# A change to a kernel

A Trainium2 kernel in raw Bass. Each change is traced through the code before it is run; then its result is given, and at the end why.

## The inputs

The reference program's inputs, by name, type and shape:

~~~text
L0_attn_x: float32 [8, 1024, 128]
L0_attn_ln_w: float32 [128]
L0_attn_ln_b: float32 [128]
L0_attn_in_proj_w: float32 [128, 800]
L0_attn_conv_w: float32 [512, 4]
L0_attn_conv_b: float32 [512]
L0_attn_dt_bias: float32 [32]
L0_attn_A_log: float32 [32]
L0_attn_D_skip: float32 [32]
L0_attn_rms_w: float32 [256]
L0_attn_out_proj_w: float32 [256, 128]
L0_attn_mlp_w1: float32 [128, 512]
L0_attn_mlp_b1: float32 [512]
L0_attn_mlp_w2: float32 [512, 128]
L0_attn_mlp_b2: float32 [128]
L0_ffn_Wr: float32 [128, 8]
L0_ffn_br: float32 [8]
L0_ffn_W1: float32 [8, 128, 512]
L0_ffn_b1: float32 [8, 512]
L0_ffn_W2: float32 [8, 512, 128]
L0_ffn_b2: float32 [8, 128]
~~~

## The kernel

This version passes the check below. Parts that the changes do not touch are left out, as marked.

~~~python
from contextlib import ExitStack
import concourse.bass as bass
from concourse import mybir
F32 = mybir.dt.float32
BF16 = mybir.dt.bfloat16
I32 = mybir.dt.int32
U32 = mybir.dt.uint32
ALU = mybir.AluOpType
ACT = mybir.ActivationFunctionType
AX = mybir.AxisListType
P = 128
SEQS, LEN, D = 8, 1024, 128
# ... lines 13 to 15 left out
HEADS, HD, INNER, STATE = 32, 8, 256, 128
TAPS = 4
HALO = TAPS - 1
# ... lines 19 to 35 left out
def need(eng, sem, t, back=0):
    value = t + 1 - back
    if not isinstance(value, int) or value > 0:
        eng.wait_ge(sem, value)
carrier = [None]
def need_apart(eng, sem, t, back=0):
    need(eng, sem, t, back)
    if not isinstance(t, int):
        eng.sem_inc(carrier[0], 1)
def skewed(eng, steps, unroll, head, stages):
    def at(i, which):
        for lag, stage in stages:
            t = i - lag
            if which is None:
                if 0 <= t < steps:
                    stage(t, t % unroll)
            else:
                stage(t, (which - lag) % unroll)
# ... lines 54 to 60 left out
def build(nc, x, ln_w, ln_b, in_proj_w, conv_w, conv_b, dt_bias, A_log, D_skip, rms_w, out_proj_w,
# ... lines 62 to 65 left out
    with ExitStack() as ctx:
        ctx.enter_context(nc.allow_non_contiguous_dma(reason="columns of a few hundred biases, one element a partition"))
# ... lines 68 to 71 left out
        def sem(name):
            s = nc.alloc_semaphore(name=name)
            stage_sems.append(s)
            return s
# ... lines 76 to 95 left out
        tap_w = sb("tap_w", [P, 4, TAPS])
# ... lines 97 to 125 left out
        with ExitStack() as st:
            st.callback(stage_over)
            def sbt(name, shape, dt=F32):
                return st.enter_context(nc.sbuf_tensor(name, shape, dt))
# ... lines 130 to 154 left out
            s_x = [sem(f"n_x{g}") for g in range(STEPS)]
            (loaded, s_first, s_zrow, s_mask, s_ident, s_ones, s_masks, s_eps, s_stat, s_agg, s_root, s_sc, s_sh, s_hna, s_hc, s_hnp,
             s_turn, s_aff, s_halo, s_raw, s_raws, s_back, s_rawr, s_min, s_exp, s_ln, s_a, s_neg, s_dt, s_da, s_pc, s_post, s_pre,
             s_pg, s_gap, s_fin, s_all, s_fold) = (
                 sem("n_" + n) for n in (
# ... lines 160 to 171 left out
            def _(sp):
                for g in range(STEPS):
                    sp.dma_start(xall[:, group(g), :], x_v[g]).then_inc(s_x[g], 16)
                loads = [(wo[:, :, :], out_proj_w.rearrange("(c p) d -> p c d", p=P)),
                         (rmsw[:, :], rms_w.rearrange("(c p) -> p c", p=P)),
                         (w_in[:, :], in_proj_w[:, INNER:INNER + CONV]),
                         (tap_w[:, :, :], conv_w.rearrange("(m p) k -> p m k", p=P)),
# ... lines 179 to 254 left out
            def _(pe):
# ... lines 256 to 272 left out
                def back(q):
                    need(pe, s_raws, q)
                    need(pe, s_rawr, q, 1)
                    by_tile = pX[:, :].rearrange("p (c j h) -> p j c h", c=4, h=HEADS)
                    for j in range(4):
                        i = pe.transpose(by_tile[:, j], raws[:, q % 2, P * j:P * (j + 1)], ident[:, :])
# ... lines 279 to 327 left out
            def _(a):
# ... lines 329 to 338 left out
                def root(g):
                    need(a, s_agg, g)
                    a.activation(sd2[:, group(g)], mv[:, group(g), 1], ACT.Sqrt, bias=eps2[:, 0:1], scale=1.0 + EPS).then_inc(s_root, 1)
                def apply(g):
                    need(a, s_sh, g)
                    need(a, s_turn, g, 2)
                    for b in range(ONACT):
                        t = SEQS * g + b
                        i = a.activation(hn[:, g % 2, b, :], xall[:, t, :], ACT.Identity, bias=shift2[:, t:t + 1], scale=scale2[:, t:t + 1])
                    i.then_inc(s_hna, 1)
                def affine(g):
                    need(a, s_turn, g)
                    for h in range(2):
                        t = SEQS * g + 4 * h
                        i = a.activation(xT[:, t:t + 4, HALO:XBLK], pT[g % 2][:, h, :].rearrange("p (t c) -> p t c", c=P),
                                         ACT.Identity, bias=lnb[:, 0:1], scale=lnw[:, 0:1])
                    i.then_inc(s_aff, 1)
                def kept(q):
                    need(a, s_raw, q)
                    need(a, s_back, q, 2)
                    a.activation(raws[:, q % 2, :], pR[:, :], ACT.Copy).then_inc(s_raws, 1)
# ... lines 360 to 365 left out
                def powers(q):
                    need(a, s_pc, q)
                    a.activation(flat(pre, q), pC[q], ACT.Exp, scale=-1.0).then_inc(s_pre, 1)
# ... lines 369 to 399 left out
            def _(v):
                def statistics(g):
                    v.wait_ge(s_x[g], 16)
                    for b in range(SEQS):
                        i = v.bn_stats(stats[:, SEQS * g + b, :], xall[:, SEQS * g + b, :])
                    i.then_inc(s_stat, 1)
                def moments(g):
                    need(v, s_stat, g)
                    for b in range(SEQS):
                        i = v.bn_aggr(mv[:, SEQS * g + b, :], stats[:, SEQS * g + b, :])
                    i.then_inc(s_agg, 1)
                def invert(g):
                    need(v, s_root, g)
                    v.reciprocal(scale2[:, group(g)], sd2[:, group(g)]).then_inc(s_sc, 1)
                def shift(g):
                    need(v, s_sc, g)
                    need(v, s_agg, g)
                    v.scalar_tensor_tensor(out=shift2[:, group(g)], in0=mv[:, group(g), 0], scalar=-1.0, in1=scale2[:, group(g)],
                                           op0=ALU.mult, op1=ALU.mult).then_inc(s_sh, 1)
                def biased(q):
                    need(v, s_back, q)
                    v.tensor_tensor(dt[:, QT * q:QT * (q + 1), :], pX[:, :].rearrange("p (b h) -> p b h", h=HEADS),
                                    dtb[:, :].unsqueeze(1).broadcast_to([P, QT, HEADS]), ALU.add).then_inc(s_rawr, 1)
                def lesser(q):
                    need(v, s_rawr, q)
                    v.scalar_tensor_tensor(out=flat(work, q), in0=flat(dt, q), scalar=-1.0, in1=flat(dt, q),
                                           op0=ALU.mult, op1=ALU.min).then_inc(s_min, 1)
                def decay(q):
                    need(v, s_ln, q)
                    v.scalar_tensor_tensor(out=flat(dt, q), in0=flat(dt, q), scalar=0.0, in1=flat(work, q),
                                           op0=ALU.max, op1=ALU.add).then_inc(s_dt, 1)
                    need(v, s_dt, q)
                    v.tensor_tensor(da[:, QT * q:QT * (q + 1), :], dt[:, QT * q:QT * (q + 1), :],
                                    aneg[:, :].unsqueeze(1).broadcast_to([P, QT, HEADS]), ALU.mult).then_inc(s_da, 1)
                def weighted(q):
                    need(v, s_pre, q)
                    v.tensor_tensor(flat(pre, q), flat(pre, q), flat(dt, q), ALU.mult).then_inc(s_fin, 1)
                for g in range(STEPS):
                    statistics(g)
                    if g >= 1:
                        invert(g - 1)
                    moments(g)
                    if g >= 1:
                        shift(g - 1)
                    if g == 6:
                        v.wait_ge(s_first, 16 * FIRST)
                        biased(0)
                    if g == 7:
                        lesser(0)
                invert(STEPS - 1)
                shift(STEPS - 1)
                biased(1)
                lesser(1)
                v.tensor_copy(mean[:, :], mv[:, :, 0]).then_inc(s_all, 1)
                need(v, s_root, STEPS)
                v.reciprocal(rstd[:, :], sd1[:, :]).then_inc(s_all, 1)
                v.wait_ge(s_a, 1)
                v.tensor_scalar(aneg[:, :], expa[:, :], -1.0, None, ALU.mult).then_inc(s_neg, 1)
                biased(2)
                lesser(2)
                v.wait_ge(loaded, 16 * LOADS)
                for c in range(2):
                    v.tensor_scalar(w_out[:, c, :], wo[:, c, :], rmsw[:, c:c + 1], None, ALU.mult).then_inc(s_fold, 1)
                v.wait_ge(s_neg, 1)
                biased(3)
                lesser(3)
                for q in range(QUARTERS):
                    decay(q)
                for q in range(QUARTERS):
                    weighted(q)
        with ExitStack() as st:
            st.callback(stage_over)
            G2 = 2
            PAIRS = TILES // G2
            W = G2 * P
            WI = G2 * INNER
            BACK = SEQS // G2
            def sbt(name, shape, dt=F32):
                return st.enter_context(nc.sbuf_tensor(name, shape, dt))
            def pst(name, shape=[P, 512]):
# ... lines 480 to 485 stand in the diff
            xa = sbt("s_xa", [P, 3, WI])
            dx = sbt("s_dx", [P, 4, WI])
            gm = sbt("s_gm", [P, 3, W])
            state = sbt("s_state", [P, SEQS, INNER])
            sa = sbt("s_sa", [P, 3, WI])
            sB = sbt("s_sb", [P, 2, WI])
            y1 = sbt("s_y1", [P, 2, WI])
            y2 = sbt("s_y2", [P, WI])
            zs = sbt("s_zs", [P, 2, WI])
            yg = sbt("s_yg", [P, 2, WI])
            sq = sbt("s_sq", [P, G2, INNER])
            yt = sbt("s_yt", [P, 2, WI])
            extremes = sbt("s_extremes", [P, 8])
            extreme = sbt("s_extreme", [P, 2])
            farther = sbt("s_farther", [P, 1])
            inverse = sbt("s_inverse", [P, 1])
            farthest = sbt("s_farthest", [P, 1])
            pU = [pst("s_pU0"), pst("s_pU1")]
            pS = [pst("s_pSa"), pst("s_pSb")]
            pTr, pG, pY, pO = (pst("s_" + n) for n in ("pTr", "pG", "pY", "pO"))
            (s_z0, s_ptx, s_ptb, s_xt, s_bt, s_bs, s_cs, s_pg, s_gm, s_xa, s_dx, s_ps, s_sa, s_ua, s_sb, s_st, s_py, s_y1,
             s_y2, s_pz, s_zs, s_yg, s_sq, s_pyt, s_yt, s_po, s_o) = (sem("s_" + n) for n in (
                 "zero", "ptx", "ptb", "xt", "bt", "bs", "cs", "pg", "gm", "xa", "dx", "ps", "sa", "ua", "sb", "st", "py", "y1",
# ... lines 509 to 514 stand in the diff
            def staged(stages):
                for i in range(PAIRS + max(lag for lag, _ in stages)):
                    for lag, stage in stages:
                        if 0 <= i - lag < PAIRS:
                            stage(i - lag)
            def heads(ap):
                return ap.rearrange("p (h c) -> p h c", c=HD)
            def spread(f, p):
                return f[:, G2 * p:G2 * (p + 1), :].rearrange("p t h -> p (t h)").unsqueeze(2).broadcast_to([P, G2 * HEADS, HD])
            def columns(m):
                return pU[m % 2][:, 0:G2 * XBLK].rearrange("p (t c) -> p t c", c=XBLK)
            def by_tile(ap):
                return ap.rearrange("p (t c) -> p t c", t=G2)
            def mine(p):
                q = G2 * (p % BACK)
                return state[:, q:q + G2, :].rearrange("p t c -> p (t c)")
            @block.sync
            def _(sp):
                sp.dma_start(x_first[:, :, :], x.rearrange("b (s p) d -> s p b d", p=P)[0]).then_inc(s_xf, 16)
            @block.gpsimd
            def _(g):
                def carry_a(p):
                    need(g, s_py, p, 3)
                    need(g, s_ua, p, 3)
                    need(g, s_st, p, BACK)
                    g.tensor_tensor(heads(sa[:, p % 3, :]), heads(mine(p)), spread(gapA, p), ALU.mult).then_inc(s_sa, 1)
                def scale(p):
                    need(g, s_xt, p)
                    need(g, s_py, p, 3)
                    g.tensor_tensor(heads(xa[:, p % 3, :]), heads(xt[:, p % 2, :]), spread(pre, p), ALU.mult).then_inc(s_xa, 1)
                def skip(p):
                    need(g, s_y2, p, 4)
                    g.tensor_tensor(dx[:, p % 4, :].rearrange("p (t h c) -> p t h c", t=G2, c=HD),
                                    xt[:, p % 2, :].rearrange("p (t h c) -> p t h c", t=G2, c=HD),
                                    dskip[:, :].unsqueeze(1).unsqueeze(3).broadcast_to([P, G2, HEADS, HD]), ALU.mult).then_inc(s_dx, 1)
                def gated(p):
                    need(g, s_y1, p)
                    need(g, s_dx, p)
                    need(g, s_yg, p, 1)
                    g.tensor_tensor(y2[:, :], y1[:, p % 2, :], dx[:, p % 4, :], ALU.add).then_inc(s_y2, 1)
                    need(g, s_y2, p)
                    need(g, s_zs, p)
                    need(g, s_sq, G2 * p + 1, 2 * G2)
                    need(g, s_pyt, p, 2)
                    g.tensor_tensor(yg[:, p % 2, :], y2[:, :], zs[:, p % 2, :], ALU.mult).then_inc(s_yg, 1)
                g.tensor_tensor(mr[:, :], mean[:, :], rstd[:, :], ALU.mult).then_inc(s_mr, 1)
# ... lines 561 to 567 stand in the diff
                    def stage(p):
                        if m < 2:
                            need(pe, s_tap[3][m + 2], p, 1)
                        else:
                            need(pe, s_tap[3][m - 2], p)
                        pe.matmul(pU[m % 2][:, 0:G2 * XBLK], w_in[:, P * m:P * (m + 1)],
                                  xT[:, G2 * p:G2 * (p + 1), :].rearrange("p t c -> p (t c)"), start=True, stop=True).then_inc(s_u[m], 1)
                    return stage
                def turn_x(p):
                    need(pe, s_bt, p, 1)
                    need(pe, s_tap[3][0], p)
                    need(pe, s_tap[3][1], p)
                    for t in range(G2):
                        for m in range(2):
                            i = pe.transpose(pTr[:, INNER * t + P * m:INNER * t + P * (m + 1)], cv[:, p % 2, m, P * t:P * (t + 1)], ident[:, :])
                    i.then_inc(s_ptx, 1)
                def turn_b(p):
                    need(pe, s_xt, p)
                    need(pe, s_tap[3][2], p)
                    for t in range(G2):
                        i = pe.transpose(pTr[:, P * t:P * (t + 1)], cv[:, p % 2, 2, P * t:P * (t + 1)], ident[:, :])
                    i.then_inc(s_ptb, 1)
                def gram(p):
                    need(pe, s_bs, p)
                    need(pe, s_cs, p)
                    need(pe, s_zs, p, 2)
                    for t in range(G2):
                        r = slice(P * t, P * (t + 1))
                        i = pe.matmul(pG[:, r], bs[:, p % 2, r], cs[:, p % 3, r], start=True, stop=True)
                    i.then_inc(s_pg, 1)
                def project_z(p):
                    need(pe, s_gm, p + 1 if p + 1 < PAIRS else p)
                    for t in range(G2):
                        i = pe.matmul(pG[:, INNER * t:INNER * (t + 1)], xT[:, G2 * p + t, HALO:XBLK], w_z[:, :], start=True, stop=True)
                    i.then_inc(s_pz, 1)
                def states(p):
                    need(pe, s_bt, p)
                    need(pe, s_xa, p)
                    need(pe, s_st, p, 1)
                    for t in range(G2):
                        for c in range(2):
                            r = slice(CHUNK * c, CHUNK * (c + 1))
                            i = pe.matmul(pS[c][:, INNER * t:INNER * (t + 1)], bt[r, p % 2, P * t:P * (t + 1)],
                                          xa[r, p % 3, INNER * t:INNER * (t + 1)], start=True, stop=True)
                    i.then_inc(s_ps, 1)
                def outputs(p):
                    need(pe, s_gm, p)
                    need(pe, s_y1, p, 1)
                    for t in range(G2):
                        n = slice(INNER * t, INNER * (t + 1))
                        pe.matmul(pY[:, n], gm[:, p % 3, P * t:P * (t + 1)], xa[:, p % 3, n], start=(t == 0), stop=False,
                                  skip_group_check=True)
                    need(pe, s_sa, p)
                    need(pe, s_sb, p)
                    for t in range(G2):
                        n = slice(INNER * t, INNER * (t + 1))
                        for c, carried in enumerate((sa[:, p % 3, n], sB[:, p % 2, n])):
                            r = slice(CHUNK * c, CHUNK * (c + 1))
                            i = pe.matmul(pY[r, n], cs[:, p % 3, P * t + CHUNK * c:P * t + CHUNK * (c + 1)], carried, start=False, stop=True,
                                          skip_group_check=True)
                    i.then_inc(s_py, 1)
                def turn_out(p):
                    need(pe, s_yg, p)
                    need(pe, s_o, p, 1)
                    for c in range(2 * G2):
                        i = pe.transpose(pO[:, P * c:P * (c + 1)], yg[:, p % 2, P * c:P * (c + 1)], ident[:, :])
                    i.then_inc(s_pyt, 1)
                def out_project(p):
                    need(pe, s_yt, p)
                    for t in range(G2):
                        for c in range(2):
                            r = INNER * t + P * c
                            i = pe.matmul(pO[:, P * t:P * (t + 1)], yt[:, p % 2, r:r + P], w_out[:, c, :], start=(c == 0), stop=(c == 1))
                    i.then_inc(s_po, 1)
                staged([(0, project(0)), (0, project(1)), (3, outputs), (1, gram), (1, turn_x), (0, project(2)), (0, project(3)),
                        (2, states), (1, turn_b), (4, turn_out), (2, project_z), (4, out_project)])
                pe.wait_ge(s_all, 1)
                need(pe, s_bt, PAIRS - 1)
                pe.transpose(pTr[0:1, 0:P], farther[:, :], ident[:, :]).then_inc(s_row, 1)
            @block.scalar
            def _(a):
                def first_tap(m):
                    def stage(p):
                        if m < 2:
                            need(a, s_ptx, p, 2)
                        elif m == 2:
                            need(a, s_ptb, p, 2)
                            need(a, s_bs, p, 2)
                        else:
                            need(a, s_cs, p, 2)
                        need(a, s_u[m], p)
# ... lines 659 to 664 stand in the diff
                    a.activation(bs[:, p % 2, :], cv[:, p % 2, 2, :], ACT.Silu).then_inc(s_bs, 1)
                def silu_c(p):
                    need(a, s_tap[3][3], p)
                    need(a, s_py, p, 3)
                    a.activation(cs[:, p % 3, :], cv[:, p % 2, 3, :], ACT.Silu).then_inc(s_cs, 1)
                def silu_x(p):
                    need(a, s_ptx, p)
                    need(a, s_xa, p, 2)
                    need(a, s_dx, p, 2)
                    a.activation(xt[:, p % 2, :], pTr[:, 0:WI], ACT.Silu).then_inc(s_xt, 1)
                def silu_bt(p):
                    need(a, s_ptb, p)
                    need(a, s_ps, p, 2)
                    a.activation(bt[:, p % 2, :], pTr[:, 0:W], ACT.Silu).then_inc(s_bt, 1)
                def silu_z(p):
                    need(a, s_pz, p)
                    need(a, s_yg, p, 2)
                    a.activation(zs[:, p % 2, :], pG[:, 0:WI], ACT.Silu).then_inc(s_zs, 1)
                def turned(p):
                    need(a, s_pyt, p)
                    need(a, s_po, p, 2)
                    a.activation(yt[:, p % 2, :], pO[:, 0:WI], ACT.Copy).then_inc(s_yt, 1)
                def squares(p):
                    for t in range(G2):
                        need(a, s_sq, G2 * p + t, G2)
                        a.activation(sq[:, t, :], yg[:, p % 2, INNER * t:INNER * (t + 1)], ACT.Square,
                                     accum_out=ssq[:, G2 * p + t:G2 * p + t + 1]).then_inc(s_sq, 1)
                def projected(p):
                    need(a, s_po, p)
                    if p == 0:
                        a.wait_ge(spilled, 32)
                    a.activation(proj[:, G2 * p:G2 * (p + 1), :].rearrange("p t d -> p (t d)"), pO[:, 0:W], ACT.Copy).then_inc(s_o, 1)
                def residual_first(p):
                    q = p - PAIRS + FRONT
                    if q < 0:
                        return
                    if q == 0:
                        a.wait_ge(s_xf, 16)
                        a.wait_ge(s_mm, 1)
                    for i in range(2):
# ... lines 705 to 716 stand in the diff
                                                       scalar=tap_w[:, m, tap:tap + 1], in1=by_tile(cv[:, p % 2, m, :]),
                                                       op0=ALU.mult, op1=ALU.add).then_inc(s_tap[tap][m], 1)
                    return stage
                def mask(p):
                    need(v, s_pg, p)
                    need(v, s_py, p, 3)
                    v.tensor_tensor(by_tile(gm[:, p % 3, :]), by_tile(pG[:, 0:W]), causal[:, :].unsqueeze(1).broadcast_to([P, G2, P]),
                                    ALU.mult).then_inc(s_gm, 1)
                def add_a(p):
                    need(v, s_ps, p)
                    need(v, s_sa, p)
                    v.tensor_tensor(pS[0][:, 0:WI], sa[:, p % 3, :], pS[0][:, 0:WI], ALU.add).then_inc(s_ua, 1)
                def carry_b(p):
                    need(v, s_ua, p)
                    need(v, s_py, p, 2)
                    v.tensor_tensor(heads(sB[:, p % 2, :]), heads(pS[0][:, 0:WI]), spread(gapB, p), ALU.mult).then_inc(s_sb, 1)
                def add_b(p):
                    need(v, s_sb, p)
                    v.tensor_tensor(mine(p), sB[:, p % 2, :], pS[1][:, 0:WI], ALU.add).then_inc(s_st, 1)
                def scaled(p):
                    need(v, s_py, p)
                    need(v, s_y2, p, 2)
                    v.tensor_tensor(heads(y1[:, p % 2, :]), heads(pY[:, 0:WI]), spread(post, p), ALU.mult).then_inc(s_y1, 1)
                def extremes_of(p):
                    if 4 <= p < 12:
                        k = p - 4
                        part = post[:, TILES // 4 * (k // 2):TILES // 4 * (k // 2 + 1), :].rearrange("p t h -> p (t h)")
                        v.tensor_reduce(extremes[:, 4 * (k % 2) + k // 2:4 * (k % 2) + k // 2 + 1], part, AX.X,
                                        ALU.min if k % 2 else ALU.max).then_inc(s_far, 1)
                    if p == 14:
                        v.wait_ge(s_far, 8)
                        v.tensor_reduce(extreme[:, 0:1], extremes[:, 0:4], AX.X, ALU.max).then_inc(s_ext, 1)
                        v.tensor_reduce(extreme[:, 1:2], extremes[:, 4:8], AX.X, ALU.min).then_inc(s_ext, 1)
                    if p == 15:
                        v.wait_ge(s_ext, 2)
                        v.reciprocal(inverse[:, :], extreme[:, 1:2]).then_inc(s_inv, 1)
                    if p == 16:
                        v.wait_ge(s_inv, 1)
                        v.tensor_tensor(farther[:, :], inverse[:, :], extreme[:, 0:1], ALU.max).then_inc(s_all, 1)
                v.memset(state[:, :, :], 0.0).then_inc(s_z0, 1)
                v.wait_ge(s_z0, 1)
                staged([(0, extremes_of), (0, taps(0)), (1, mask), (3, scaled), (0, taps(2)), (2, add_a), (2, carry_b), (2, add_b)])
                v.wait_ge(s_row, 1)
                v.tensor_reduce(farthest[0:1, :], pTr[0:1, 0:P], AX.X, ALU.max).then_inc(s_all, 1)
                v.wait_ge(s_all, 2)
                v.tensor_scalar(steep[0:1, :], farthest[0:1, :], STEEP, None, ALU.is_gt).then_inc(s_all, 1)
        is_steep = nc.values_load(steep[0:1, 0:1], min_val=0, max_val=1,
                                  skip_runtime_bounds_check_because="a comparison wrote it")
        with nc.If(is_steep > 0):
            with ExitStack() as st:
                st.callback(stage_over)
                def sbt(name, shape, dt=F32):
                    return st.enter_context(nc.sbuf_tensor(name, shape, dt))
                def pst(name, shape=[P, 512]):
                    return st.enter_context(nc.psum_tensor(name, shape, F32))
                dts, das = pre, post
                upto = sbt("g_upto", [P, P])
                after = sbt("g_after", [P, P])
                cv = sbt("g_cv", [P, 4, P])
                xs, bs, cs, bt, ud, ed, wt = (sbt("g_" + n, [P, P]) for n in ("xs", "bs", "cs", "bt", "ud", "ed", "wt"))
                gram_ = sbt("g_gram", [P, P])
                xt, zs, xd, xr, dx, y0, y1, y2, yg, sq, yt = (sbt("g_" + n, [P, INNER]) for n in (
                    "xt", "zs", "xd", "xr", "dx", "y0", "y1", "y2", "yg", "sq", "yt"))
                da_t, e_upto, e_after, e_all = (sbt("g_" + n, [P, HEADS]) for n in ("da", "eupto", "eafter", "eall"))
                state = sbt("g_state", [P, SEQS, INNER])
                decayed = sbt("g_decayed", [P, INNER])
                pU = [pst("g_pU0"), pst("g_pU1")]
                pTr, pG, pD, pY, pS, pO = (pst("g_" + n) for n in ("pTr", "pG", "pD", "pY", "pS", "pO"))
                (s_masks, s_const, s_done, s_u, s_tap, s_xs, s_b, s_c, s_z, s_pz, s_ptr, s_xt, s_bt, s_da, s_sums, s_exp, s_pg,
                 s_g, s_xd, s_xr, s_dx, s_ud, s_pd, s_ed, s_w, s_py, s_pi, s_ps, s_dec, s_ya, s_yb, s_yc, s_yg, s_pyt, s_yt,
                 s_po) = (sem("g_" + n) for n in (
                     "masks", "const", "done", "u", "tap", "xs", "b", "c", "z", "pz", "ptr", "xt", "bt", "da", "sums", "exp", "pg",
                     "g", "xd", "xr", "dx", "ud", "pd", "ed", "w", "py", "pi", "ps", "dec", "ya", "yb", "yc", "yg", "pyt", "yt",
                     "po"))
                s_dts = sem("g_dts")
                block = st.enter_context(nc.Block())
                def flat1(ap):
                    return ap.rearrange("p a c -> p (a c)")
                def heads(ap):
                    return ap.rearrange("p (h c) -> p h c", c=HD)
                def over_channels(f):
# ... lines 798 to 815 left out
                def _(pe):
                    pe.wait_ge(s_masks, 4)
                    with pe.Fori(0, TILES) as t:
# ... lines 819 to 823 left out
                        i.then_inc(s_u, 1)
                        need(pe, s_xs, t)
                        pe.matmul(pG[:, P:P + INNER], xs[:, :], w_z[:, :], start=True, stop=True).then_inc(s_pz, 1)
                        pe.wait_ge(s_tap, 4 * t + 4)
                        for m in range(3):
                            i = pe.transpose(pTr[:, P * m:P * (m + 1)], cv[:, m, :], ident[:, :])
# ... lines 830 to 861 left out
                def _(a):
                    with a.Fori(0, TILES) as t:
                        need(a, s_u, t)
                        for m in range(4):
                            i = a.activation(cv[:, m, :], pU[m // 2][:, XBLK * (m % 2):XBLK * (m % 2) + P], ACT.Identity,
                                             bias=tap_b[:, m:m + 1], scale=tap_w[:, m, 0:1])
                        i.then_inc(s_tap, 1)
# ... lines 869 to 873 left out
                        a.activation(bs[:, :], cv[:, 2, :], ACT.Silu).then_inc(s_b, 1)
                        a.activation(cs[:, :], cv[:, 3, :], ACT.Silu).then_inc(s_c, 1)
# ... lines 876 to 884 left out
                        a.activation(yt[:, :], pO[:, 0:2 * P], ACT.Copy).then_inc(s_yt, 1)
                        a.activation(sq[:, :], yg[:, :], ACT.Square, accum_out=ssq[:, bass.ds(t, 1)]).then_inc(s_done, 1)
                        need(a, s_po, t)
                        a.activation(at_tile(proj, t), pO[:, 2 * P:3 * P], ACT.Copy).then_inc(s_done, 1)
                @block.vector
                def _(v):
# ... lines 891 to 895 left out
                    with v.Fori(0, TILES) as t:
                        need(v, s_u, t)
                        v.tensor_copy(xs[:, :], xT[:, bass.ds(t, 1), HALO:XBLK].rearrange("p a c -> p (a c)")).then_inc(s_xs, 1)
                        v.tensor_copy(da_t[:, :], at_tile(das, t)).then_inc(s_da, 1)
                        for tap in range(1, TAPS):
                            v.wait_ge(s_tap, 4 * t + tap)
                            for m in range(4):
                                c0 = XBLK * (m % 2) + tap
                                i = v.scalar_tensor_tensor(out=cv[:, m, :], in0=pU[m // 2][:, c0:c0 + P], scalar=tap_w[:, m, tap:tap + 1],
                                                           in1=cv[:, m, :], op0=ALU.mult, op1=ALU.add)
                            i.then_inc(s_tap, 1)
# ... lines 907 to 933 left out
        with ExitStack() as st:
# ... lines 935 to 937 left out
            def sbt(name, shape, dt=F32):
                return st.enter_context(nc.sbuf_tensor(name, shape, dt))
# ... lines 940 to 958 left out
            s_x = [sem(f"m_x{k}") for k in range(2)]
            (s_r, s_res, s_h0, s_h0b, s_pT, s_hT, s_ph, s_h1a, s_h1b, s_pm, s_at, s_un, s_x1, s_xl, s_keep, s_px, s_xlT, s_pl,
             s_lg, s_hn) = (sem("m_" + n) for n in (
                 "r", "res", "h0", "h0b", "pT", "hT", "ph", "h1a", "h1b", "pm", "at", "un", "xone", "xl", "keep", "px",
                 "xlT", "pl", "lg", "hn"))
            s_ph2 = sem("m_ph2")
            s_extra2 = sem("m_extra2")
            s_st = [sem(f"m_st{i}") for i in range(3)]
            s_var = [sem(f"m_var{i}") for i in range(3)]
            s_sd = [sem(f"m_sd{i}") for i in range(3)]
            s_rs = [sem(f"m_rs{i}") for i in range(3)]
# ... lines 970 to 998 left out
            def _(a):
                def root(n):
                    def stage(g, m):
                        k = m % NB
                        need(a, s_var[n], g)
                        need(a, s_rs[n], g, NB)
                        a.activation(sd[:, n, k], mv[:, n, k, :, 1], ACT.Sqrt, bias=eps[:, 0:1]).then_inc(s_sd[n], 1)
                    return stage
                def centre_x(g, m):
# ... lines 1008 to 1011 left out
                    for i in range(G):
                        t = bass.ds(G * g + i, 1)
                        ins = a.activation(res[:, m % NB, i, :], rows[:, t, 0:D].rearrange("p a d -> p (a d)"), ACT.Identity, bias=minus_m[:, t], scale=rstd[:, t])
                    ins.then_inc(s_res, 1)
                def turned(g, m):
                    need(a, s_pT, g)
                    need(a, s_ph, g, NB)
                    a.activation(hT[:, m % NB, :], pT[:, 0:N], ACT.Identity, bias=lnb[:, 0:1], scale=lnw[:, 0:1]).then_inc(s_hT, 1)
# ... lines 1020 to 1027 left out
                def turned_xl(g, m):
                    need(a, s_px, g)
                    need(a, s_pl, g, NB)
                    a.activation(xlT[:, m % NB, :], pX[:, 0:N], ACT.Copy).then_inc(s_xlT, 1)
                a.activation(sd_y[:, :], ssq[:, :], ACT.Sqrt, bias=eps[:, 0:1], scale=1.0 / INNER).then_inc(s_extra2, 1)
                skewed8(a, [(0, centre_x), (1, root(0)), (7, root(1)), (10, root(2)), (3, turned), (12, turned_xl), (4, relus)])
            @block.vector
            def _(v):
                def x1_of(g):
                    return lambda i: x1[:, bass.ds(G * g + i, 1), :].rearrange("p a d -> p (a d)")
                def statistics(n, of):
                    def stage(g, m):
                        need(v, s_rs[n], g, NB)
                        need(v, (s_h0, s_at, s_x1)[n], g)
                        for i in range(G):
                            ins = v.bn_stats(stats[:, n, m % NB, i, :], of(g, m % NB)(i))
                        ins.then_inc(s_st[n], 1)
                    return stage
                def moments(n):
                    def stage(g, m):
                        need_apart(v, s_st[n], g)
                        for i in range(G):
                            ins = v.bn_aggr(mv[:, n, m % NB, i, :], stats[:, n, m % NB, i, :])
                        ins.then_inc(s_var[n], 1)
                    return stage
# ... lines 1053 to 1095 left out
                def invert(n):
                    def stage(g, m):
                        need(v, s_sd[n], g)
                        v.reciprocal(rs[:, n, m % NB], sd[:, n, m % NB]).then_inc(s_rs[n], 1)
                    return stage
# ... lines 1101 to 1146 left out
        with ExitStack() as st:
            st.callback(stage_over)
            def sbt(name, shape, dt=F32):
                return st.enter_context(nc.sbuf_tensor(name, shape, dt))
# ... lines 1151 to 1161 left out
            SET = 4
            SETS = 2 * TILES // SET
# ... lines 1164 to 1168 left out
            s_hot, s_mm, s_rows = sem("r_hot"), sem("r_mm"), sem("r_rows")
            s_here, s_high, s_low, s_bits = (sem("r_" + n) for n in ("here", "high", "low", "bits"))
# ... lines 1171 to 1185 left out
            s_c, s_v, s_ex, s_exp, s_q, s_pg, s_tot, s_end, s_off, s_pos, s_pi, s_go = (
                sem("r_" + n) for n in ("c", "v", "ex", "exp", "q", "pg", "tot", "end", "off", "pos", "pi", "go"))
            s_digit, s_cand, s_later, s_found, s_cnt_v, s_cnt_a, s_hi, s_low_i, s_lo, s_fine = (
                sem("r_" + n) for n in ("digit", "cand", "later", "found", "cnt_v", "cnt_a", "hi", "low_i", "lo", "fine"))
# ... lines 1190 to 1198 left out
            def sets(eng, stage):
                for k in range(4):
                    stage(0, k)
                with eng.Fori(1, SETS // 4 - 1) as j:
                    for k in range(4):
                        stage(j, k)
                for k in range(4):
                    stage(SETS // 4 - 1, k)
# ... lines 1207 to 1258 left out
            def _(a):
# ... lines 1260 to 1262 left out
                a.activation(lo[:, :], lo_i[:, :], ACT.Copy, scale=2.0 ** -LOW).then_inc(s_lo, 1)
# ... lines 1264 to 1272 left out
                def low_digit(j, k):
# ... lines 1274 to 1276 left out
                    a.activation(digits[:, k, :, 1, :], here[:, k], ACT.Identity, scale=own[:, 0:1]).then_inc(s_low, 1)
                sets(a, low_digit)
            @block.tensor
            def _(pe):
# ... lines 1281 to 1295 left out
                def place(j, k):
# ... lines 1297 to 1300 left out
                    for u in range(SET):
                        first, last = (isinstance(i, int) and (i, u) == x for x in ((0, 0), (SETS - 1, SET - 1)))
                        ins = pe.matmul(pL[:, 0:2 * COLS], hot[:, k, u, :], digits[:, k, u].rearrange("p d c -> p (d c)"),
                                        start=first, stop=last)
# ... lines 1305 to 1307 left out
            def _(v):
# ... lines 1309 to 1370 left out
                for first, last in ((0, COARSE - 1), (COARSE, ROUNDS - 1)):
                    for i in range(first, last + 1):
                        counts(i)
                        if i > first:
                            proceed(i - 1)
                            if i < last:
# ... lines 1377 to 1380 left out
                        if i < last:
                            next_cand(i)
                    proceed(last)
                    need(v, s_found, last + (2 if last >= COARSE else 1))
                    if last < ROUNDS - 1:
# ... lines 1386 to 1451 left out
        with ExitStack() as st:
# ... lines 1453 to 1464 left out
            def sbt(name, shape, dt=F32):
                return st.enter_context(nc.sbuf_tensor(name, shape, dt))
# ... lines 1467 to 1491 left out
            s_in = [sem(f"c_in{g}") for g in range(GROUPS)]
            (s_ys2, s_st, s_var, s_nm, s_sd, s_rs, s_sh, s_yna, s_ot, s_out) = (
                sem("c_" + n) for n in ("ys", "st", "var", "minus", "sd", "rs", "shift", "yna", "ot", "out"))
# ... lines 1495 to 1502 left out
            def in_turn(steps, stages):
                for i in range(steps + max(lag for lag, _ in stages)):
                    for lag, stage in stages:
                        if 0 <= i - lag < steps:
                            stage(i - lag)
# ... lines 1508 to 1510 left out
            s_we = [sem("e_we0"), sem("e_we1")]
            s_xg = [sem(f"e_xg{k}") for k in range(RING)]
            s_scat = [sem(f"e_scat{k}") for k in range(RING)]
            (s_rows, s_turned, s_bias, s_g1, s_g2, s_gate, s_pt, s_xgT, s_ph, s_h, s_po, s_o, s_pb, s_yo) = (
                sem("e_" + n) for n in ("rows", "turned", "bias", "g1", "g2", "gate", "pt", "xgT", "ph", "h", "po", "o", "pb", "yo"))
            block = st.enter_context(nc.Block())
            def staged(stages):
                in_turn(TOTAL, stages)
            def expert(n):
                return n // STEP
            def columns(n):
                return slice(starts[n], starts[n + 1])
# ... lines 1523 to 1548 left out
            def _(g):
# ... lines 1550 to 1566 left out
                staged([(0, fetch), (LAG, leave)])
# ... lines 1568 to 1579 left out
            def _(pe):
# ... lines 1581 to 1611 left out
                staged([(2, up), (3, down), (4, back), (0, turn)])
            @block.scalar
            def _(a):
# ... lines 1615 to 1628 left out
                a.activation(bcols[:, :], pB[:, 0:NR], ACT.Copy).then_inc(s_bias, 1)
                a.wait_ge(s_bias, 1)
                staged([(2, silus), (3, outs)])
# ... lines 1632 to 1635 left out
                def normal(g):
                    need(a, s_sh, g)
                    for i in range(widths[g]):
                        t = first_tile[g] + i
                        ins = a.activation(ys[:, t, :], ys[:, t, :], ACT.Identity, bias=c_sh[:, g, i:i + 1], scale=c_rs[:, g, i:i + 1])
# ... lines 1641 to 1643 left out
            def _(v):
                def gates_of(n):
# ... lines 1646 to 1648 left out
                    v.tensor_tensor(g1[:, k, 0:w], xg[:, k, 0:w, D], is_first[:, columns(n)], ALU.mult).then_inc(s_g1, 1)
                    v.tensor_tensor(g2[:, k, 0:w], xg[:, k, 0:w, D + 1], is_other[:, columns(n)], ALU.mult).then_inc(s_g2, 1)
# ... lines 1651 to 1665 left out
                staged([(4, results), (0, fetched), (0, gates_of)])
# ... lines 1667 to 1703 left out
~~~

## The check

Each version is built for the chip and then run in the instruction-level simulator with its race detector on. The run must end, and the outputs must be finite and agree with the reference within bounds. A version can fail by a data race, a semaphore race, a deadlock, NaN or inf, wrong values, a read of memory that it has not written, or a refusal by the build. The simulator fills memory that was never written with NaN and refuses most reads of bytes that still belong to an earlier tile.

## Change 1, to the kernel above

~~~diff
--- before.py
+++ after.py
@@ -480,6 +480,7 @@
                 return st.enter_context(nc.psum_tensor(name, shape, F32))
             cv = sbt("s_cv", [P, 2, 4, W])
             bs = sbt("s_bs", [P, 2, W])
+            last = sbt("s_last", [P, 2, 2, W])
             cs = sbt("s_cs", [P, 3, W])
             xt = sbt("s_xt", [P, 2, WI])
             bt = sbt("s_bt", [P, 2, W])
@@ -509,6 +510,7 @@
                  "y2", "pz", "zs", "yg", "sq", "pyt", "yt", "po", "o"))
             s_u, s_tap0, s_tap1, s_tap2, s_tap3 = ([sem(f"s_{n}{m}") for m in range(4)] for n in ("u", "ta", "tb", "tc", "td"))
             s_tap = [s_tap0, s_tap1, s_tap2, s_tap3]
+            s_last = [sem("s_last2"), sem("s_last3")]
             s_far, s_ext, s_inv, s_all, s_row = (sem("s_" + n) for n in ("far", "ext", "inv", "all", "row"))
             s_xf, s_mr, s_mm = (sem("s_" + n) for n in ("xfirst", "mr", "mm"))
             block = st.enter_context(nc.Block())
@@ -561,7 +563,13 @@
                 g.wait_ge(s_mr, 1)
                 g.tensor_scalar(minus_m[:, :], mr[:, :], -1.0, None, ALU.mult).then_inc(s_mm, 1)
                 g.wait_ge(s_z0, 1)
-                staged([(1, carry_a), (1, scale), (3, gated), (1, skip)])
+                def add_last(m):
+                    def stage(p):
+                        need(g, s_tap[2][m], p)
+                        need(g, s_last[m - 2], p)
+                        g.tensor_tensor(cv[:, p % 2, m, :], cv[:, p % 2, m, :], last[:, p % 2, m - 2, :], ALU.add).then_inc(s_tap[3][m], 1)
+                    return stage
+                staged([(1, carry_a), (1, scale), (3, gated), (1, skip), (0, add_last(2)), (0, add_last(3))])
             @block.tensor
             def _(pe):
                 def project(m):
@@ -659,6 +667,13 @@
                         a.activation(by_tile(cv[:, p % 2, m, :]), columns(m)[:, :, 0:P], ACT.Identity,
                                      bias=tap_b[:, m:m + 1], scale=tap_w[:, m, 0:1]).then_inc(s_tap[0][m], 1)
                     return stage
+                def last_tap(m):
+                    def stage(p):
+                        need(a, s_tap[3][m], p, 2)
+                        need(a, s_u[m], p)
+                        a.activation(by_tile(last[:, p % 2, m - 2, :]), columns(m)[:, :, TAPS - 1:TAPS - 1 + P], ACT.Copy,
+                                     scale=tap_w[:, m, TAPS - 1:TAPS]).then_inc(s_last[m - 2], 1)
+                    return stage
                 def silu_b(p):
                     need(a, s_tap[3][2], p)
                     need(a, s_pg, p, 2)
@@ -705,12 +720,12 @@
                         t = 2 * q + i
                         a.activation(res[:, q, i, :], x_first[:, t, :], ACT.Identity, bias=minus_m[:, t:t + 1], scale=rstd[:, t:t + 1])
                 staged([(0, first_tap(0)), (0, first_tap(1)), (1, silu_b), (1, silu_c), (5, projected), (1, silu_x), (0, first_tap(2)),
-                        (0, first_tap(3)), (1, silu_bt), (4, turned), (4, squares), (2, silu_z), (2, residual_first)])
+                        (0, first_tap(3)), (0, last_tap(2)), (0, last_tap(3)), (1, silu_bt), (4, turned), (4, squares), (2, silu_z), (2, residual_first)])
             @block.vector
             def _(v):
                 def taps(m0):
                     def stage(p):
-                        for tap in range(1, TAPS):
+                        for tap in range(1, TAPS if m0 == 0 else TAPS - 1):
                             for m in (m0, m0 + 1):
                                 need(v, s_tap[tap - 1][m], p)
                                 v.scalar_tensor_tensor(out=by_tile(cv[:, p % 2, m, :]), in0=columns(m)[:, :, tap:tap + P],
~~~

### Trace

1. The diff, hunk by hunk.
- SBUF tensor `last`, [P, 2, 2, W] fp32 with W = 256: 4096 bytes per partition.
- Semaphores `s_last[0]` and `s_last[1]`, for m = 2 and m = 3.
- Pool: `add_last(2)` and `add_last(3)` at lag 0, after `skip`. They read `cv` and `last`, write `cv` and increment `s_tap[3][2]` and `s_tap[3][3]`.
- ScalarE: `last_tap(m)` reads `pU[m % 2]`, scales by `tap_w[:, m, 3:4]`, writes `last` and increments `s_last[m - 2]`. It is staged at lag 0 after `first_tap(3)`.
- VectorE: `taps(2)` runs taps 1 and 2 only; `taps(0)` keeps taps 1 to 3.

2. Arithmetic and shapes. `columns(m)` is [P, 2, XBLK]. The slice `TAPS - 1:TAPS - 1 + P` is 3:131, which the removed tap 3 also read as `tap:tap + P`. The output `by_tile(last[:, p % 2, m - 2, :])` is [P, 2, 128]. After tap 2, `cv` holds bias plus three taps, and the Pool add supplies w3·u. The sum is the same up to rounding, so no wrong value comes from here.

3. Operands. Both Pool inputs and its output are SBUF, so the rule that GpSimd cannot touch PSUM is kept. ScalarE may read PSUM, and the Trainium skill's ScalarE page allows scale as a per-partition pointer. Is `ACT.Copy` with a pointer scale accepted by the builder? The printed Copy uses have an immediate scale or none, and pointer scales go with Identity. The Trainium skill mentions special operand handling for Copy but no prohibition of this form. A small doubt about the build remains. Space grows by 4 KiB and the total cannot be formed, since persistent tensors are left out.

4. Who fills `last` before its first read? At p = 0, `last_tap(2)` calls `need(a, s_tap[3][2], 0, 2)`, value -1, so no wait, then `need(a, s_u[2], 0)`, which waits for 1. It writes slot 0 and raises `s_last[0]` to 1. `add_last(2)` at p = 0 waits `s_tap[2][2]` >= 1 and `s_last[0]` >= 1. The bytes are written first. At p = 2, slot 0 is reused: `last_tap` waits `s_tap[3][2]` >= 1, meaning the Pool add of p = 0 is complete. At p = 5, slot 1, the wait is >= 4, meaning p = 3 is complete. Reuse is closed by that line.

5. `cv` hand-over. VectorE tap 2 increments `s_tap[2][m]`, and Pool waits for it before the in-place add. `silu_b`, `silu_c` and `turn_b` wait on `s_tap[3][m]`, which is now raised on Pool completion. `first_tap(2)` at p = 2 waits `s_ptb` and `s_bs` >= 1. Both follow `s_tap[3][2]` >= 1, so the Pool write of p = 0 is finished. For m = 3, `s_cs` plays that part. Each counter has one incrementing engine: VectorE for m = 0 and 1, Pool for m = 2 and 3. No mixed counter arises.

6. Refill of `pU`. `project(0)` at p = 1 waits `s_tap[3][2]` >= 1. That increment follows both `s_tap[2][2]` (VectorE finished reading) and `s_last[0]` (ScalarE finished reading). PE therefore cannot overwrite bank `pU[0]` under a reader. `project(2)` waits `s_tap[3][0]`, still from VectorE tap 3 of m = 0. Matmul against readers is closed.

7. Deadlock, at iteration i. Pool needs `s_y1` for pair i-3 in `gated` before it reaches `add_last` for pair i. `scaled(i-3)` needs `outputs(i-3)`, which sits on PE after `project(0)` and `project(1)` of pair i. Those need `s_tap[3][2]` and `s_tap[3][3]` for pair i-1, from Pool's previous iteration. `scale(i-1)` needs `silu_x(i-1)`, which precedes `first_tap(2)` of pair i on ScalarE and needs `turn_x(i-1)`. That follows `gram(i-1)`, whose `silu_b` and `silu_c` need, of Pool, only its iteration i-1. `add_last(i)` needs `taps(2)` on VectorE, after `scaled(i-3)`, and ScalarE's `last_tap(i)`, which waits on Pool's iteration i-2. At i = 0, Pool skips its lagged stages, and `s_z0` comes from VectorE's first memset. At the last pair the same edges stand and nothing waits on a pair beyond PAIRS - 1. No cycle appears.

8. Are the two readers of one `pU` bank kept apart? ScalarE's order is `first_tap(2)`, `first_tap(3)`, `last_tap(2)`, `last_tap(3)`. `first_tap(2)` raises `s_tap[0][2]` to 1. VectorE, in `taps(2)` at p = 0, then reads `columns(2)` in bank `pU[0]` for tap 1, `columns(3)` in `pU[1]`, and both again for tap 2. `last_tap(2)` waits only `s_tap[3][2]` for pair -2 and `s_u[2]` >= 1. It has no wait on `s_tap[1][2]` or `s_tap[2][2]`. After `first_tap(3)` it can start reading `pU[0]` while VectorE is in tap 1 or tap 2 on the same bank and the same four quadrants. `last_tap(3)` likewise meets VectorE on `pU[1]`.

9. Does any indirect edge close this? VectorE's taps wait `s_tap[tap - 1][m]`, never `s_last`. ScalarE's next wait involving VectorE for this pair comes after the reads. In the removed form, ScalarE read first and VectorE's tap 1 waited for it, so no two engines had the bank together. The same holds elsewhere: `gram` waits `s_zs`, `project_z` waits `s_gm`, and `turn_b` waits `s_xt`. The pair in step 8 is unordered at p = 0, at p = 5 and at the last pair.

10. Do two reads count? They carry no data hazard. However, the Trainium skill's PSUM page says two engines on one bank and quadrant at once raise `PSUM_COLLISION`, reads against reads included, with ScalarE-read against VectorE-read measured. The check names a PSUM bank conflict among its races. If its detector follows that rule, it is met at the first pair.

11. Weighing. Slot reuse, refill, counters and values all hold. The single open access is `last_tap` reading `pU[m % 2]` beside VectorE's taps 1 and 2, with no semaphore between them. If read-against-read is tolerated by the simulator, the version passes. The minor doubt is the Copy operand. The forecast is a bank conflict at p = 0.

Verdict before the run: it fails with a data race (chance of passing: 40 in 100).

### Result

The version failed with a data race.

~~~text
PsumBankConflict: PSUM bank conflict (core 0): Activation READ(s_pU0) and the earlier DVE READ(s_pU0) both use PSUM bank 0, partitions 0-31, and nothing orders them: the earlier instruction is DVE instruction #177 and engine Activation is only synchronized with DVE instructions through #176.
Prior Instruction I-4699 : DVE TensorScalarPtr wait:S[s_ta2]>=1 out=[dt.float32@s_cv_set+512:[[2048, 128], [1, 256]]] in=[dt.float32@s_pU0_set+1:[[512, 128], [131, 2], [1, 128]], dt.float32@tap_w_set+9:[[16, 128], [1, 1]], dt.float32@s_cv_set+512:[[2048, 128], [1, 256]]] op0=AluOpType.mult reverse0=False op1=AluOpType.add reverse1=False apply_transpose=False is_tensor_scalar_addr=False is_scalar_tensor_tensor=True is_tensor_tensor_scan=False negate_second_output=False  update:S[s_tb2]++1
Current Instruction I-3303 : ACT Activation wait:S[s_u2]>=1 out=[dt.float32@s_last_set:[[1024, 128], [1, 256]]] in=[dt.float32@s_pU0_set+3:[[512, 128], [131, 2], [1, 128]], 0, dt.float32@tap_w_set+11:[[16, 128], [1, 1]], 0] func=ActivationFunctionType.Copy  update:S[s_last2]++1
~~~

## Trying a fix

Step 8 found this fault: DVE #177, the `s_ta2` wait with `s_tb2` increment, is tap 1 on `s_pU0`; `last_tap(2)`, I-3303, knows DVE only through #176. A repair must make both `last_tap` stages wait for `s_tap[2][m]`, VectorE's last read of that bank.

~~~diff
--- before.py
+++ after.py
@@ -671,4 +671,5 @@
                     def stage(p):
                         need(a, s_tap[3][m], p, 2)
+                        need(a, s_tap[2][m], p)
                         need(a, s_u[m], p)
                         a.activation(by_tile(last[:, p % 2, m - 2, :]), columns(m)[:, :, TAPS - 1:TAPS - 1 + P], ACT.Copy,
~~~

VectorE's tap 2 is its last read of `columns(m)` for m = 2 and 3, so ScalarE now has each bank alone, and the Pool add still holds back PE's refill. The new risk is a deadlock, but `taps(2)` needs only ScalarE stages placed before `last_tap`, and the PE work it depends on does too. The next tap 2 increment follows the wait. What remains is a hidden second fault, such as the Copy scale's arithmetic. Chance of passing: 88 in 100.

The patched version passed the check.

The run confirms that the wait for `s_tap[2][m]` orders both `last_tap` reads after VectorE's tap 2, and that it closes no cycle of waits at this size. The word "must" before the run was too strong: VectorE's tap 1 for m = 2 and 3 could wait for `s_last[m - 2]` instead, which would order the same reads the other way round. The patched version was not run on a chip. It cures the fault and keeps the change. It gives up the overlap of ScalarE's last tap with VectorE's taps 1 and 2 of the same m, and `silu_bt` and the later ScalarE stages stand behind that wait.

## Why change 1 failed

The deciding rule, that two engines on one bank and quadrant must be ordered even when both read, is in the message and in the Trainium skill's PSUM page. Before the change, tap 3 was VectorE's own read and tap 1 waited for ScalarE's only read. That page measured ScalarE-read with VectorE-read raising `PSUM_COLLISION` and mostly returning wrong data, so a chip is exposed whenever the reads overlap. This kernel on a chip: not run.

The trace in hindsight. Step 8 decided it and step 9 closed the indirect routes. One sentence of step 10 is false: the check as printed does not name a PSUM bank conflict; it lists a data race, and the result counts the bank conflict as one. Recounted: `last` is 2·2·256·4 = 4096 bytes; the `last_tap` wait at p = 5 is 5+1-2 = 4; `project(0)` at p = 1 waits for 1+1-1 = 1.

Step 10 left open whether read against read counts; the result settles that it does. Step 3's doubt about `ACT.Copy` with a pointer scale is settled for the build and for the simulator's values, since the patched version keeps the operand and passes. Step 3 rightly formed no space total, because persistent tensors are left out. Step 7's absence of a cycle agrees with the patched version, which adds one more wait to each `last_tap` stage.

To carry over. When a PSUM read moves from one engine to another, check that it is ordered against every remaining read of that bank and quadrant by any other engine, not only against the writer and the refill.
